# A change to a kernel

A Trainium2 kernel in Tile for eight cores. Each change is traced through the code before it is run; then its result is given, and at the end why.

## The inputs

From the reference program:

~~~python
kernel_name = 'mk_macaron_d1_jaxref_r4_16e6c2'
_drawn_inputs = setup_float32
def setup_float32(seed: int=0):
    np.random.seed(seed)
    _w = jnp.asarray
    def _L0_attn_setup():
        import jax, jax.numpy as jnp
        import numpy as np
        B, T, C = (4, 1024, 256)
        H = 16
        LS = 64
        EPS = 1e-06
        def rmsnorm(x, w):
            xf = x.astype(jnp.float32)
            y = xf * jax.lax.rsqrt(jnp.mean(xf * xf, axis=-1, keepdims=True) + EPS)
            return y.astype(x.dtype) * w
        key = jax.random.key(0)
        k1, k2, k3 = jax.random.split(key, 3)
        x = jax.random.normal(k1, (B, T, C), dtype=jnp.float32)
        w_qkv = jax.random.normal(k2, (C, 3 * C), dtype=jnp.float32) * (1.0 / np.sqrt(C))
        ln_w = jnp.ones((C,), dtype=jnp.float32)
        w_proj = jax.random.normal(k3, (C, C), dtype=jnp.float32) * (1.0 / np.sqrt(C))
        return {'x': x, 'w_qkv': w_qkv, 'ln_w': ln_w, 'w_proj': w_proj}
    _L0_attn_in = _L0_attn_setup()
    def _L0_ffn_setup():
        import jax, jax.numpy as jnp
        import numpy as np
        B, S, H = (4, 512, 256)
        E, K = (8, 2)
        I_R, I_S = (4 * H, 8 * H)
        CAP_FACTOR = 1.25
        SCALE = 1.0
        key = jax.random.key(0)
        ks = jax.random.split(key, 9)
        std = 0.02
        return {'x': jax.random.normal(ks[0], (B, S, H), jnp.float32), 'router_w': std * jax.random.normal(ks[1], (E, H), jnp.float32), 'rg': std * jax.random.normal(ks[2], (E, H, I_R), jnp.float32), 'ru': std * jax.random.normal(ks[3], (E, H, I_R), jnp.float32), 'rd': std * jax.random.normal(ks[4], (E, I_R, H), jnp.float32), 'sg': std * jax.random.normal(ks[5], (H, I_S), jnp.float32), 'su': std * jax.random.normal(ks[6], (H, I_S), jnp.float32), 'sd': std * jax.random.normal(ks[7], (I_S, H), jnp.float32)}
    _L0_ffn_in = _L0_ffn_setup()
    _d = {'L0_attn_x': _L0_attn_in['x'], 'L0_attn_w_qkv': _L0_attn_in['w_qkv'], 'L0_attn_ln_w': _L0_attn_in['ln_w'], 'L0_attn_w_proj': _L0_attn_in['w_proj'], 'L0_ffn_router_w': _L0_ffn_in['router_w'], 'L0_ffn_rg': _L0_ffn_in['rg'], 'L0_ffn_ru': _L0_ffn_in['ru'], 'L0_ffn_rd': _L0_ffn_in['rd'], 'L0_ffn_sg': _L0_ffn_in['sg'], 'L0_ffn_su': _L0_ffn_in['su'], 'L0_ffn_sd': _L0_ffn_in['sd']}
    _x0 = _d['L0_attn_x']
    _d['L0_attn_x'] = jax.random.normal(jax.random.fold_in(jax.random.key(0), 1), (2, 2048, 256), dtype=_x0.dtype)
    del _x0
    return _d
def setup_float32(seed=0):
    import zlib
    import numpy as np
    out = dict(_drawn_inputs(seed))
    spreads = {'L0_attn_ln_w': (1.0, 0.2)}
    factors = {'L0_ffn_router_w': 3.758, 'L0_ffn_rg': 3.293, 'L0_ffn_ru': 3.254, 'L0_ffn_rd': 3.248}
    for name, (base, spread) in spreads.items():
        noise = np.random.default_rng([zlib.crc32(name.encode()), seed]).standard_normal(out[name].shape)
        drawn = base * np.exp(spread * noise) if base else spread * noise
        out[name] = jnp.asarray(drawn.astype(out[name].dtype))
    for name, factor in factors.items():
        out[name] = (out[name] * factor).astype(out[name].dtype)
    return out
def setup_inputs():
    return {k: jnp.asarray(v).astype(jnp.bfloat16) for k, v in setup_float32(0).items()}
~~~

## The kernel

This version passes the check below. Parts that the changes do not touch are left out, as marked.

~~~python
from contextlib import nullcontext
import numpy as np
import ml_dtypes
import concourse.bass as bass
from concourse import mybir
from concourse.replica_groups import get_cc_xor_peer_info
F32 = mybir.dt.float32
BF = mybir.dt.bfloat16
FH = mybir.dt.float16
I32 = mybir.dt.int32
U32 = mybir.dt.uint32
ALU = mybir.AluOpType
ACTF = mybir.ActivationFunctionType
AX = mybir.AxisListType.X
GROUPS = [list(range(8))]
CORE = ("core_a", "core_b", "hbm")
EPS_LN = 1e-5
EPS_ATT = 1e-6
EPS_MOE = float(np.finfo(np.float32).eps)
NEG = -1e30
def input_shard_spec():
    return {
        "L0_attn_x": ("core_a", ("core_b", "hbm"), None),
        "L0_ffn_rg": (CORE, None, None),
        "L0_ffn_ru": (CORE, None, None),
        "L0_ffn_rd": (CORE, None, None),
    }
def _constants():
# ... lines 29 to 37 left out
    before = np.zeros((128, 15, 4, 8), np.float32)
# ... lines 39 to 47 left out
    causal = np.tile(causal1, (1, 8))
# ... lines 49 to 57 left out
    ca = np.concatenate([causal, basel.reshape(128, 1024), np.tile(caust, (1, 4))], axis=1).astype(
# ... lines 59 to 67 left out
    ebase = np.tile(640.0 * e8, 4)
# ... lines 69 to 78 left out
    ).astype(np.float32)
    return [np.ascontiguousarray(a) for a in (cb, ca, ch, cf)]
def kernel(tc, ins, outs):
    nc = tc.nc
# ... lines 83 to 95 left out
    ):
        pid = nc.vector.partition_id()
        xb = pp.tile([128, 4, 256], BF, name="xb")
        xv = x_in[0].rearrange("(t p) c -> p t c", p=128)
        nc.sync.dma_start(out=xb[:, 0:2], in_=xv[:, 0:2])
        nc.sync.dma_start(out=xb[:, 2:4], in_=xv[:, 2:4])
        cb = cp.tile([128, cb_np.shape[1]], BF, name="cb")
        nc.scalar.dma_start(out=cb[:], in_=cb_d[:, :])
        cf = cp.tile([128, cf_np.shape[1]], F32, name="cf")
        nc.scalar.dma_start(out=cf[:], in_=cf_d[:, :])
        ch = cp.tile([128, ch_np.shape[1]], FH, name="ch")
# ... lines 107 to 122 left out
        rw = cp.tile([8, 256], BF, name="rw")
        nc.sync.dma_start(out=rw[:], in_=ins["L0_ffn_router_w"][:, :])
        lnw = cp.tile([128, 2], BF, name="lnw")
        nc.scalar.dma_start(out=lnw[:], in_=ins["L0_attn_ln_w"].rearrange("(k p) -> p k", p=128))
        w_sg = wp.tile([128, 2, 2048], BF, name="w_sg")
        w_su = wp.tile([128, 2, 2048], BF, name="w_su")
        w_sd = wp.tile([128, 16, 256], BF, name="w_sd")
        w_rg = wp.tile([128, 2, 1024], BF, name="w_rg")
        w_ru = wp.tile([128, 2, 1024], BF, name="w_ru")
        w_rd = wp.tile([128, 8, 256], BF, name="w_rd")
        w_qkv = wp.tile([128, 2, 768], BF, name="w_qkv")
        w_pr = wp.tile([128, 2, 256], BF, name="w_pr")
        ca = cp.tile([128, ca_np.shape[1]], BF, name="ca")
# ... lines 136 to 140 left out
        for c in range(4):
            s = slice(c * 512, (c + 1) * 512)
            nc.sync.dma_start(out=w_sg[:, :, s], in_=sg_v[:, :, s])
            nc.sync.dma_start(out=w_su[:, :, s], in_=su_v[:, :, s])
        def hold(w, src):
            nc.gpsimd.tensor_copy(w[(slice(0, 1), 0, slice(0, 1))], src)
        def load_routed(src):
            for w, n in ((w_rg, "rg"), (w_ru, "ru"), (w_rd, "rd")):
                hold(w, src)
                nc.sync.dma_start(out=w[:], in_=ins["L0_ffn_" + n][0].rearrange("(k p) i -> p k i", p=128))
        def load_rest(src):
            hold(w_sd, src)
            nc.sync.dma_start(out=w_sd[:], in_=ins["L0_ffn_sd"].rearrange("(k p) i -> p k i", p=128))
            hold(w_qkv, src)
            nc.sync.dma_start(out=w_qkv[:], in_=ins["L0_attn_w_qkv"].rearrange("(k p) i -> p k i", p=128))
            hold(w_pr, src)
            nc.sync.dma_start(out=w_pr[:], in_=ins["L0_attn_w_proj"].rearrange("(k p) i -> p k i", p=128))
            nc.gpsimd.tensor_copy(ca[0:1, 0:1], src)
            nc.sync.dma_start(out=ca[:], in_=ca_d[:, :])
        scr = cp.tile([128, 1], F32, name="scr")
        zeros = cp.tile([128, 512], BF, name="zeros")
        nc.vector.memset(zeros[:], 0.0)
        def warm(n):
            wps = ps.tile([128, 512], F32, name="wps", tag="gu", bufs=6)
            for _ in range(n):
                nc.tensor.matmul(wps[:], zeros[:, 0:128], zeros[:], start=True, stop=True)
        nc.scalar.activation(scr[:], zeros[:, 0:1], ACTF.Silu)
        rwT = cp.tile([128, 2, 8], BF, name="rwT")
        rsum = cp.tile([128, 8], F32, name="rsum")
        osel = cp.tile([32, 4], BF, name="osel")
        before = cp.tile([32, 8, 32], BF, name="before")
        def router_setup():
            tp = ps.tile([128, 2, 8], BF, name="tp", tag="tp")
            for k in range(2):
                nc.tensor.transpose(tp[:, k, :], rw[:, k * 128 : (k + 1) * 128], ident[0:8, 0:8])
            nc.vector.tensor_copy(rwT[:], tp[:])
            rsp = ps.tile([128, 8], F32, name="rsp", tag="tp")
            for k in range(2):
                nc.tensor.matmul(rsp[:], ones, rwT[:, k, :], start=k == 0, stop=k == 1)
            nc.vector.tensor_copy(rsum[:], rsp[:])
        def core_setup():
            nc.vector.tensor_copy(osel[:], oselc[:, bass.ds(pid * 4, 4)])
            nc.vector.tensor_copy(
                before[:].rearrange("p c x -> p (c x)"), beforec[:, bass.ds((7 - pid) * 32, 256)]
            )
        iotaw = cp.tile([128, 128, 8], FH, name="iotaw")
        hmask = cp.tile([128, 2, 8, 64], FH, name="hmask")
        lnq = cp.tile([128, 2], F32, name="lnq")
        vbd = pp.tile([128, 4, 2, 8, 2, 17], FH, name="vbd")
        every = pp.tile([128, 4, 8, 256], BF, name="every")
        def late_setup():
            nc.vector.tensor_copy(iotaw[:], iota0.unsqueeze(2).broadcast_to((128, 128, 8)))
            with tc.issue_after(pows[-1].ins):
                nc.gpsimd.memset(vbd[:], 0.0)
                nc.gpsimd.memset(vbd[0:64, :, :, :, 0, 16:17], 1.0)
                nc.gpsimd.memset(vbd[64:128, :, :, :, 1, 16:17], 1.0)
            nc.vector.tensor_tensor(lnq[:], lnw[:], lnw[:], ALU.mult)
            nc.vector.tensor_scalar(lnq[:], lnq[:], 0.25, None, ALU.mult)
            for k in range(2):
                nc.vector.tensor_scalar(
                    hmask[:, k].rearrange("p h c -> p (h c)"), hmaskc, lnq[:, k : k + 1], None, ALU.mult
                )
# ... lines 203 to 207 left out
        def powm(out_ap, in_ap, n):
            with tc.high_priority():
                pows.append(nc.gpsimd.tensor_tensor(out_ap, in_ap, mhalf[:, 0:n], ALU.pow))
        def ln_stats(xt, mv, tiles):
            for t in tiles:
                st = wk.tile([128, 6], F32, name="st", tag="st", bufs=4)
                nc.vector.bn_stats(st[:], xt[:, t, :])
                nc.vector.bn_aggr(mv[:, t, :], st[:])
        def ln_rstd(mv, rstd, t0, n):
            ve = wk.tile([128, n], F32, name="ve", tag="ve%d" % n, bufs=4)
            nc.vector.tensor_scalar(ve[:], mv[:, t0 : t0 + n, 1], EPS_LN, None, ALU.add)
            powm(rstd[:, t0 : t0 + n], ve[:], n)
        def ln_apply(xt, xln, mv, rstd, t, eng):
            return eng.tensor_scalar(
                xln, xt[:, t, :], mv[:, t, 0:1], rstd[:, t : t + 1], ALU.subtract, ALU.mult
            )
        def transposed(xln, xlnT, t):
            tp = ps.tile([128, 2, 128], FH, name="tp", tag="tp")
            for k in range(2):
                nc.tensor.transpose(tp[:, k, :], xln[:, t, k * 128 : (k + 1) * 128], identh)
            nc.scalar.copy(xlnT[:, :, t * 128 : (t + 1) * 128], tp[:])
        def glu(w_g, w_u, k_it, rhsT, n, hT):
            for it in range(k_it):
                s = slice(it * 128, (it + 1) * 128)
                gu = ps.tile([128, 2, 256], F32, name="gu", tag="gu", bufs=6)
                for w, o in ((w_g, gu[:, 0, :n]), (w_u, gu[:, 1, :n])):
                    for k in range(2):
                        nc.tensor.matmul(o, w[:, k, s], rhsT[:, k, :n], start=k == 0, stop=k == 1)
                a = wk.tile([128, 512], F32, name="a", tag="silu", bufs=4)
                nc.scalar.activation(a[:, :n], gu[:, 0, :n], ACTF.Silu)
                last = nc.vector.tensor_tensor(hT[:, it, :n], gu[:, 1, :n], a[:, :n], ALU.mult)
            return last
        def ffn(layer, xt, xln, xlnT, mv, rstd, xraw=None, front=None, down_first=0):
            L = str(layer)
            rows = nc.dram_tensor("rows" + L, (128, 8, 1024), FH)
            eo = nc.dram_tensor("eo" + L, (8, 128, 1280), BF)
            b48 = (128, 4, 8)
            b248 = (128, 2, 4, 8)
            lg = wk.tile([128, 4, 8], F32, name="lg")
            mx = pp.tile([128, 4, 8], F32, name="mx", tag="mx")
            is01 = pp.tile([128, 2, 4, 8], F32, name="is01", tag="is01")
            selT = pp.tile([32, 128], BF, name="selT", tag="selT")
            selA = pp.tile([32, 8, 128], BF, name="selA", tag="selA")
            hS = pp.tile([128, 16, 512], BF, name="hS", tag="hS")
            xg = wk.tile([128, 5, 256], FH, name="xg")
            idx = wk.tile([128, 2, 4], I32, name="idx")
            wv = wk.tile([128, 2, 4], F32, name="wv")
            d = {}
            def router_logits():
                lp = ps.tile([128, 4, 8], F32, name="lp", tag="tp")
                for t in range(4):
                    ts = slice(t * 128, (t + 1) * 128)
                    for k in range(2):
                        src = xlnT if xraw is None else xraw
                        nc.tensor.matmul(lp[:, t, :], src[:, k, ts], rwT[:, k, :], start=k == 0, stop=k == 1)
                d["lp"] = lp
            def router_offset():
                mw = wk.tile([128, 4, 8], F32, name="mw")
                nc.vector.tensor_tensor(
                    mw[:], mv[:, :, 0:1].broadcast_to(b48), rsum[:].unsqueeze(1).broadcast_to(b48), ALU.mult
                )
                d["mw"] = mw
            def router_top2():
                if xraw is None:
                    nc.vector.tensor_copy(lg[:], d["lp"][:])
                else:
                    nc.vector.tensor_tensor(lg[:], d["lp"][:], d["mw"][:], ALU.subtract)
                mi = wk.tile([128, 4, 8], U32, name="mi")
                for t in range(4):
                    nc.vector.max(mx[:, t, :], lg[:, t, :])
                for t in range(4):
                    nc.vector.max_index(mi[:, t, :], mx[:, t, :], lg[:, t, :])
                nc.vector.tensor_tensor(
                    is01[:],
                    iota8.unsqueeze(1).unsqueeze(2).broadcast_to(b248),
                    mi[:, :, 0:2].rearrange("p t s -> p s t").unsqueeze(3).broadcast_to(b248),
                    ALU.is_equal,
                )
                sel = wk.tile([128, 4, 8], BF, name="sel")
                d["sel"] = sel
                nc.vector.tensor_tensor(sel[:], is01[:, 0], is01[:, 1], ALU.add)
            def selection_transposed():
                sel = d["sel"]
                sT = ps.tile([32, 128], F32, name="sT", tag="tp")
                nc.tensor.matmul(sT[:], sel[:].rearrange("p t e -> p (t e)"), ident, start=True, stop=True)
                nc.vector.tensor_copy(selT[:], sT[:])
            def send():
                with tc.collective(
                    replica_groups=GROUPS, shared_outs=[selA[:], rows[:, :, :]], sems=2, stream="sel"
                ) as cc:
                    inc = cc.remote_dma_broadcast_einops(
                        selA[:], selT[:], remote_sem=cc.sems[0], repeat="R p f -> S p R f"
                    )
                    inc2 = cc.remote_dma_broadcast_einops(
                        rows[:, :, :],
                        xln[:].rearrange("p t c -> p (t c)"),
                        remote_sem=cc.sems[1],
                        repeat="R p f -> S p R f",
                    )
                    cc.wait_inc(cc.sems[0], inc, acquire=[selA[:]])
                    cc.wait_inc(cc.sems[1], inc2, acquire=[rows[:, :, :]])
                if layer == 0:
                    load_routed(selA[0:1, 7, 0:1])
            def own_column():
                op = ps.tile([128, 8, 4], F32, name="op", tag="tp")
                for c in range(8):
                    nc.tensor.matmul(op[:, c, :], selA[:, c, :], osel[:], start=True, stop=True)
                own = wk.tile([128, 32], BF, name="own")
                nc.vector.tensor_copy(own[:], op[:].rearrange("p c t -> p (c t)"))
                d["own"] = own
            def own_places():
                own = d["own"]
                pp2 = ps.tile([128, 2, 32], F32, name="pp2", tag="tp")
                nc.tensor.matmul(pp2[:, 0, :], ones, own[:], start=True, stop=True)
                nc.tensor.matmul(pp2[:, 1, :], tri2, own[:], start=True, stop=True)
                scn = wk.tile([128, 32], F32, name="scn")
                nc.vector.tensor_tensor_scan(scn[:], scanm, pp2[:, 0, :], 0.0, ALU.mult, ALU.add)
                val = wk.tile([128, 32], I32, name="val")
                nc.vector.scalar_tensor_tensor(val[:], scn[:], 4095.0, pp2[:, 1, :], ALU.add, ALU.add)
                lo_i = wk.tile([128, 32], I32, name="lo_i")
                nc.vector.tensor_scalar(lo_i[:], val[:], 127, None, ALU.bitwise_and)
                hi = wk.tile([128, 32], I32, name="hi")
                nc.vector.tensor_scalar(hi[:], val[:], 7, None, ALU.arith_shift_right)
                lo = wk.tile([128, 32], FH, name="lo")
                nc.vector.tensor_copy(lo[:], lo_i[:])
                hoh = wk.tile([128, 5, 32], FH, name="hoh")
# ... lines 334 to 340 left out
                rh = wk.tile([128, 5, 32], FH, name="rh")
                nc.vector.tensor_tensor(rh[:], hoh[:], rowid.unsqueeze(1).broadcast_to(b532), ALU.mult)
                d["lo"], d["rh"] = lo, rh
                d["lp2"] = ps.tile([128, 5], F32, name="lp2", tag="tp")
            def one_hot(jb):
                oh = wk.tile([128, 128, 8], FH, name="oh", tag="oh", bufs=4)
                nc.vector.tensor_tensor(
                    oh[:],
                    iotaw[:],
                    d["lo"][:, jb * 8 : jb * 8 + 8].unsqueeze(1).broadcast_to((128, 128, 8)),
                    ALU.is_equal,
                )
                d["oh", jb] = oh
            def place(jb):
                for j in range(8 * jb, 8 * jb + 8):
                    nc.tensor.matmul(
                        d["lp2"][:], d["oh", jb][:, :, j % 8], d["rh"][:, :, j], start=j == 0, stop=j == 31
                    )
            def fetch():
                lst = wk.tile([128, 5], I32, name="lst")
                nc.vector.tensor_scalar(lst[:], d["lp2"][:], 2048.0, None, ALU.add)
                rows_v = rows[:, :, :].rearrange("p c (t f) -> (p c t) f", t=4)
                for i in range(5):
                    nc.gpsimd.indirect_dma_start(
                        out=xg[:, i, :],
                        out_offset=None,
                        in_=rows_v,
                        in_offset=bass.IndirectOffsetOnAxis(ap=lst[:, i : i + 1], axis=0),
                    )
                if layer == 0:
                    load_rest(xg[0:1, 4, 0:1])
            ua = {}
            def pe(it, c0=0, n=512):
                s = slice(it * 128, (it + 1) * 128)
                if n == 256:
                    gu = ps.tile([128, 2, 256], F32, name="gu", tag="gu", bufs=6)
                    g, u = gu[:, 0, :], gu[:, 1, :]
                else:
                    g = ps.tile([128, 512], F32, name="g", tag="gu", bufs=6)[:]
                    u = ps.tile([128, 512], F32, name="u", tag="gu", bufs=6)[:]
                for w, o in ((w_sg, g), (w_su, u)):
                    for k in range(2):
                        nc.tensor.matmul(o, w[:, k, s], xlnT[:, k, c0 : c0 + n], start=k == 0, stop=k == 1)
                a = wk.tile([128, 512], F32, name="a", tag="silu", bufs=4)
                nc.scalar.activation(a[:, :n], g, ACTF.Silu)
                ua[it, c0] = (u, a)
            def mul(it, c0=0, n=512):
                u, a = ua.pop((it, c0))
                nc.vector.scalar_tensor_tensor(hS[:, it, c0 : c0 + n], u, 0.5, a[:, :n], ALU.mult, ALU.mult)
            def token_scale():
                ms = wk.tile([128, 4], F32, name="ms")
                nc.vector.tensor_tensor(ms[:], rstd[:], rstd[:], ALU.mult)
                nc.vector.tensor_tensor(ms[:], ms[:], mv[:, :, 1], ALU.mult)
                nc.vector.tensor_scalar(ms[:], ms[:], EPS_MOE, None, ALU.add)
                r2 = wk.tile([128, 4], F32, name="r2")
                powm(r2[:], ms[:], 4)
                d["r2"] = r2
            def combine_weights():
                r2 = d["r2"]
                if xraw is not None:
                    nc.vector.tensor_tensor(r2[:], r2[:], rstd[:], ALU.mult)
                dd = wk.tile([128, 4], F32, name="dd")
                nc.vector.tensor_tensor(dd[:], mx[:, :, 0], mx[:, :, 1], ALU.subtract)
                nc.vector.tensor_tensor(dd[:], dd[:], r2[:], ALU.mult)
                th = wk.tile([128, 4], F32, name="th")
                nc.scalar.activation(th[:], dd[:], ACTF.Tanh, scale=0.5)
                hw = wk.tile([128, 2, 4], F32, name="hw")
                d["th"], d["hw"] = th, hw
            def carry():
                cap = ps.tile([32, 128], F32, name="cap", tag="tp")
                for c in range(8):
                    nc.tensor.matmul(cap[:], before[:, c, :], selA[:, c, :], start=c == 0, stop=c == 7)
                d["cap"] = cap
            def token_places():
                th, hw = d["th"], d["hw"]
                nc.vector.tensor_scalar(hw[:, 0], th[:], 0.25, 0.25, ALU.mult, ALU.add)
                nc.vector.tensor_scalar(hw[:, 1], th[:], -0.25, 0.25, ALU.mult, ALU.add)
                car = wk.tile([32, 1], F32, name="car")
                nc.vector.tensor_reduce(car[:], d["cap"][:], AX, ALU.add)
                posT = wk.tile([32, 128], F32, name="posT")
                nc.vector.tensor_tensor_scan(posT[:], onesf[0:32, :], selT[:], car[:], ALU.mult, ALU.add)
                posh = wk.tile([32, 128], FH, name="posh")
                nc.vector.tensor_scalar(posh[:], posT[:], -1.0, 1000.0, ALU.add, ALU.min)
                d["posh"] = posh
            def token_index():
                pt2 = ps.tile([128, 32], FH, name="pt2", tag="tp")
                nc.tensor.transpose(pt2[:], d["posh"][:], identh[0:32, 0:32])
                po = wk.tile([128, 32], I32, name="po")
                nc.vector.tensor_copy(po[:], pt2[:])
                hio = wk.tile([128, 32], I32, name="hio")
                nc.vector.tensor_scalar(hio[:], po[:], 7, None, ALU.arith_shift_right)
                va = wk.tile([128, 4, 8], F32, name="va")
                nc.vector.tensor_scalar(va[:].rearrange("p t e -> p (t e)"), po[:], 640.0, None, ALU.is_lt)
                r1 = wk.tile([128, 32], F32, name="r1")
                nc.vector.scalar_tensor_tensor(r1[:], hio[:], -639.0, ebase, ALU.mult, ALU.add)
                va2 = wk.tile([128, 2, 4, 8], F32, name="va2")
                nc.vector.tensor_tensor(va2[:], is01[:], va[:].unsqueeze(1).broadcast_to(b248), ALU.mult)
                ro = wk.tile([128, 4, 8], F32, name="ro")
                nc.vector.scalar_tensor_tensor(
                    ro[:].rearrange("p t e -> p (t e)"), po[:], 5.0, r1[:], ALU.mult, ALU.add
                )
                vs = wk.tile([128, 2, 4], F32, name="vs")
                nc.vector.tensor_reduce(vs[:], va2[:], AX, ALU.add)
                rr = wk.tile([128, 2, 4, 8], F32, name="rr")
                nc.vector.tensor_tensor(rr[:], va2[:], ro[:].unsqueeze(1).broadcast_to(b248), ALU.mult)
                nc.vector.tensor_tensor(wv[:], d["hw"][:], vs[:], ALU.mult)
                idxf = wk.tile([128, 2, 4], F32, name="idxf")
                nc.vector.tensor_reduce(idxf[:], rr[:], AX, ALU.add)
                nc.vector.tensor_copy(idx[:], idxf[:])
            ordered = tc.manual_schedule(engines={mybir.EngineType.PE, mybir.EngineType.DVE})
            with ordered:
                if layer == 0:
                    start, normalise, transpose = front
                    start()
                    router_offset()
                    router_logits()
                    warm(3)
                    normalise()
                    router_top2()
                    transpose()
                    selection_transposed()
                    send()
                    core_setup()
                    pe(0)
                    late_setup()
                    pe(1)
                    token_scale()
                    mul(0)
                    own_column()
                    pe(2)
                    mul(1)
                    own_places()
                    pe(3)
                    one_hot(0)
                    one_hot(1)
                    mul(2)
                    pe(4)
                    place(0)
                    place(1)
                    one_hot(2)
                    one_hot(3)
                    mul(3)
                    pe(5)
                    place(2)
                    place(3)
                    mul(4)
                    fetch()
                    for it in range(6, 16):
                        pe(it)
                        mul(it - 1)
                        if it == 8:
                            carry()
                        if it == 9:
                            combine_weights()
                        if it == 10:
                            token_places()
                    mul(15)
                else:
                    half = [(it, 0, 256) for it in range(16)] + [(it, 256, 256) for it in range(16)]
                    done = [0, 0]
                    def ahead(n, lag=3):
                        for _ in range(n):
                            pe(*half[done[0]])
                            done[0] += 1
                            behind(lag)
                    def behind(lag):
                        while done[1] < done[0] - lag:
                            mul(*half[done[1]])
                            done[1] += 1
                    ahead(6)
                    router_logits()
                    ahead(2)
                    router_top2()
                    ahead(2, 4)
                    selection_transposed()
                    send()
                    token_scale()
                    ahead(4)
                    own_column()
                    behind(2)
                    ahead(1)
                    own_places()
                    ahead(1)
                    one_hot(0)
                    one_hot(1)
                    ahead(2)
                    place(0)
                    place(1)
                    one_hot(2)
                    one_hot(3)
                    ahead(2)
                    place(2)
                    place(3)
                    behind(2)
                    fetch()
                    ahead(4, 2)
                    carry()
                    combine_weights()
                    ahead(2, 2)
                    token_places()
                    ahead(6, 1)
                    behind(0)
            acc = {}
            def down(t):
                dp = ps.tile([128, 256], F32, name="dp", tag="gu", bufs=6)
                acc[t] = dp
                if xraw is not None:
                    nc.tensor.matmul(dp[:], ident, xt[:, t, :], start=True, stop=False)
                for k in range(16):
                    nc.tensor.matmul(
                        dp[:],
                        hS[:, k, t * 128 : (t + 1) * 128],
                        w_sd[:, k, :],
                        start=k == 0 and xraw is None,
                        stop=False,
                    )
            for t in range(down_first):
                down(t)
            token_index()
            wdiag = pp.tile([128, 4, 2, 128], FH, name="wdiag", tag="wdiag")
            for t in range(4):
                for i in range(2):
                    nc.gpsimd.tensor_scalar(wdiag[:, t, i, :], identh, wv[:, i, t : t + 1], None, ALU.mult)
            eos = pp.tile([128, 5, 256], BF, name="eos", tag="eos")
            chunks = ((0, 2), (2, 2), (4, 1))
            with tc.collective(
                replica_groups=GROUPS, shared_outs=[eo[:, :, :]], sems=len(chunks), stream="eo"
            ) as cc:
                for ch_, (i0, ni) in enumerate(chunks):
                    n = ni * 128
                    xgT = wk.tile([128, 2, 256], FH, name="xgT", tag="xgT")
                    tp = ps.tile([128, 2, 256], FH, name="tp", tag="tp")
                    for i in range(ni):
                        for k in range(2):
                            nc.tensor.transpose(
                                tp[:, k, i * 128 : (i + 1) * 128],
                                xg[:, i0 + i, k * 128 : (k + 1) * 128],
                                identh,
                            )
                    nc.scalar.copy(xgT[:, :, :n], tp[:, :, :n])
                    hR = wk.tile([128, 8, 256], BF, name="hR", tag="hR")
                    last = glu(w_rg, w_ru, 8, xgT, n, hR)
                    for i in range(ni):
                        ep = ps.tile([128, 256], F32, name="ep", tag="gu", bufs=6)
                        for k in range(8):
                            nc.tensor.matmul(
                                ep[:], hR[:, k, i * 128 : (i + 1) * 128], w_rd[:, k, :], start=k == 0, stop=k == 7
                            )
                        nc.scalar.copy(eos[:, i0 + i, :], ep[:])
                    fs = slice(i0 * 256, (i0 + ni) * 256)
                    inc = cc.remote_dma_broadcast_einops(
                        eo[:, :, fs],
                        eos[:, i0 : i0 + ni, :].rearrange("p i f -> p (i f)"),
                        remote_sem=cc.sems[ch_],
                        repeat="R p f -> S R p f",
                    )
                    cc.wait_inc(cc.sems[ch_], inc, acquire=[eo[:, :, fs]])
            eo_v = eo[:, :, :].rearrange("e p (i f) -> (e p i) f", f=256)
            def gather(t):
                yg = wk.tile([128, 2, 256], BF, name="yg", tag="yg", bufs=4)
                for i in range(2):
                    nc.gpsimd.indirect_dma_start(
                        out=yg[:, i, :],
                        out_offset=None,
                        in_=eo_v,
                        in_offset=bass.IndirectOffsetOnAxis(ap=idx[:, i, t : t + 1], axis=0),
                    )
                return yg
            def combine(t, yg):
                for i in range(2):
                    nc.tensor.matmul(acc[t][:], wdiag[:, t, i, :], yg[:, i, :], start=False, stop=i == 1)
                return acc[t]
            return gather, combine, down
        def attention(t, xp, xt, xnew, mv, rstd):
            xl = wk.tile([128, 1, 256], FH, name="xl", bufs=4)
            st = wk.tile([128, 6], F32, name="st", tag="st", bufs=4)
            with tc.issue_after(applied[t - 1].ins) if t >= 2 else nullcontext():
                nc.vector.bn_stats(st[:], xp[:])
            nc.vector.bn_aggr(mv[:, t, :], st[:])
            nc.scalar.copy(xt[:, t, :], xp[:])
            if t == 0:
                nc.scalar.activation(scr[:], mv[:, t, 0:1], ACTF.Exp, scale=0.0)
            ln_rstd(mv, rstd, t, 1)
            pows_at[t] = pows[-1]
            yield
            applied[t] = ln_apply(xt, xl[:, 0, :], mv, rstd, t, nc.vector)
            tp = ps.tile([128, 2, 128], FH, name="tp", tag="tp")
            for k in range(2):
                nc.tensor.transpose(tp[:, k, :], xl[:, 0, k * 128 : (k + 1) * 128], identh)
            xT = wk.tile([128, 2, 256], FH, name="xT", bufs=4)
            nc.scalar.copy(
                xT[:].rearrange("p k (g r c) -> p (k g) r c", g=2, r=2),
                tp[:].rearrange("p k (g c) -> p (k g) c", g=2).unsqueeze(2).broadcast_to((128, 4, 2, 64)),
            )
            yield
            qk = ps.tile([128, 512], F32, name="qk", tag="gu", bufs=6)
            for k in range(2):
                nc.tensor.matmul(qk[:], xT[:, k, 64:192], w_qkv[:, k, 0:512], start=k == 0, stop=k == 1)
            ssq = wk.tile([128, 2], F32, name="ssq", bufs=4)
            sqj = wk.tile([128, 256], BF, name="sqj", bufs=4)
            for i in range(2):
                nc.scalar.activation(
                    sqj[:], qk[:, i * 256 : (i + 1) * 256], ACTF.Square, accum_out=ssq[:, i : i + 1]
                )
            rqk = wk.tile([128, 2], F32, name="rqk", bufs=4)
# ... lines 646 to 648 left out
            vp = ps.tile([128, 2, 256], F32, name="vp", tag="gu", bufs=6)
# ... lines 650 to 662 left out
            for hp in range(2):
                r = slice(64 * hp, 64 * hp + 64)
                nc.scalar.copy(
                    vbd[r, vb, :, :, hp, 0:16].rearrange("p g a d -> p (g a) d"), vv[r, :, hp, :]
                )
            yield
            qkn = wk.tile([128, 512], FH, name="qkn", bufs=3)
            nc.vector.tensor_scalar(qkn[:, 0:256], qk[:, 0:256], rqk[:, 0:1], None, ALU.mult)
            nc.scalar.activation(qkn[:, 256:512], qk[:, 256:512], ACTF.Copy, scale=rqk[:, 1:2])
            tq = ps.tile([128, 4, 128], FH, name="tq", tag="tp")
            for i in range(4):
                nc.tensor.transpose(tq[:, i, :], qkn[:, i * 128 : (i + 1) * 128], identh)
            qkT = wk.tile([128, 4, 128], FH, name="qkT", bufs=4)
            nc.scalar.copy(qkT[:], tq[:])
            yield
            kbd = wk.tile([128, 2, 2, 8, 64], FH, name="kbd", bufs=3)
            for k, gs, eng in ((0, slice(0, 2), nc.vector), (1, slice(0, 2), nc.vector)):
                shape = (128, gs.stop - gs.start, 8, 64)
                eng.tensor_tensor(
# ... lines 682 to 686 left out
            nm = wk.tile([128, 16], F32, name="nm", bufs=4)
            for k in range(2):
                S = ps.tile([128, 512], F32, name="S", tag="gu", bufs=6)
# ... lines 690 to 701 left out
                )
            yield
            nmb = wk.tile([128, 2, 16], BF, name="nmb", bufs=4)
            nc.vector.tensor_copy(nmb[:, 0, :], nm[:])
            nc.vector.tensor_tensor(nmb[:, 1, :], nm[:], nmb[:, 0, :], ALU.subtract)
            nt = ps.tile([128, 128], F32, name="nt", tag="tp")
# ... lines 708 to 711 left out
            PT = wk.tile([128, 8, 128], FH, name="PT", bufs=3)
            for k in range(2):
                ST = ps.tile([128, 4, 128], F32, name="ST", tag="gu", bufs=6)
                for a in range(4):
                    for g in range(2):
                        nc.tensor.matmul(
                            ST[:, a, 64 * g : 64 * g + 64],
                            kbd[:, k, g, 2 * a : 2 * a + 2, :].rearrange("p h c -> p (h c)"),
                            qkT[:, k, 64 * g : 64 * g + 64],
                            start=a == 0 and g == 0,
                            stop=False,
                            skip_group_check=True,
                        )
                for a in range(4):
                    nc.tensor.matmul(
                        ST[:, a, :], basel[:, 4 * k + a, :], baser[0:96, t, :], start=False, stop=True,
                        skip_group_check=True,
                    )
                nc.scalar.activation(PT[:, 4 * k : 4 * k + 4, :], ST[:], ACTF.Exp)
            yield
            if t == 3:
                nc.scalar.activation(scr[:], PT[:, 0, 0:1], ACTF.Silu)
                warm(2)
            yp = ps.tile([128, 8, 34], F32, name="yp", tag="gu", bufs=6)
            for a in range(8):
                for g in range(2):
                    nc.tensor.matmul(
                        yp[64 * g : 64 * g + 64, a, :],
                        PT[:, a, 64 * g : 64 * g + 64],
                        vbd[:, vb, g, a].rearrange("p h d -> p (h d)"),
                        start=True,
                        stop=True,
                    )
            ypv = yp[:].rearrange("p a (h d) -> p (a h) d", h=2)
            rec = wk.tile([128, 16], F32, name="rec", bufs=4)
            nc.vector.reciprocal(rec[:], ypv[:, :, 16])
            y = wk.tile([128, 16, 16], FH, name="y", bufs=4)
            nc.vector.tensor_tensor(
                y[:], ypv[:, :, 0:16], rec[:].unsqueeze(2).broadcast_to((128, 16, 16)), ALU.mult
            )
            yield
            if t >= 2:
                warm(2)
            ty = ps.tile([128, 2, 128], FH, name="ty", tag="tp")
            yf = y[:].rearrange("p h d -> p (h d)")
            for k in range(2):
                nc.tensor.transpose(ty[:, k, :], yf[:, k * 128 : (k + 1) * 128], identh)
            yT = wk.tile([128, 2, 128], FH, name="yT", bufs=4)
            nc.scalar.copy(yT[:], ty[:])
            op = ps.tile([128, 256], F32, name="op", tag="gu", bufs=6)
            for k in range(2):
                nc.tensor.matmul(op[:], yT[:, k, :], w_pr[:, k, :], start=k == 0, stop=k == 1)
            nc.vector.tensor_tensor(xnew[:, t, :], op[:], xt[:, t, :], ALU.add)
            yield
        def pipeline(gens, skew):
            live = [True] * len(gens)
            step = 0
            while any(live):
                for i, g in enumerate(gens):
                    if live[i] and step >= i * skew:
                        try:
                            next(g)
                        except StopIteration:
                            live[i] = False
                step += 1
        x1 = pp.tile([128, 4, 256], F32, name="x1")
        x2 = pp.tile([128, 4, 256], F32, name="x2")
        x3 = pp.tile([128, 4, 256], BF, name="x3")
        xln = [pp.tile([128, 4, 256], FH, name="xln%d" % i) for i in range(2)]
        xlnT = [pp.tile([128, 2, 512], FH, name="xlnT%d" % i) for i in range(2)]
        mv = [pp.tile([128, 4, 2], F32, name="mv%d" % i) for i in range(3)]
        rstd = [pp.tile([128, 4], F32, name="rstd%d" % i) for i in range(3)]
        xraw = pp.tile([128, 2, 512], BF, name="xraw")
        def start():
            warm(5)
            for h in range(2):
                ln_stats(xb, mv[0], range(2 * h, 2 * h + 2))
                ln_rstd(mv[0], rstd[0], 2 * h, 2)
            for t in range(4):
                tp = ps.tile([128, 2, 128], BF, name="tp", tag="tp")
                for k in range(2):
                    nc.tensor.transpose(tp[:, k, :], xb[:, t, k * 128 : (k + 1) * 128], ident)
                nc.scalar.copy(xraw[:, :, t * 128 : (t + 1) * 128], tp[:])
                if t % 2 == 1:
                    warm(3)
            router_setup()
            warm(3)
        def normalise0():
            for t in range(4):
                ln_apply(xb, xln[0][:, t, :], mv[0], rstd[0], t, nc.vector)
        def transposed0():
            for t in range(4):
                transposed(xln[0], xlnT[0], t)
        gather0, combine0, down0 = ffn(0, xb, xln[0], xlnT[0], mv[0], rstd[0], xraw, (start, normalise0, transposed0))
        x1p = {}
        yg0 = {t: gather0(t) for t in range(2)}
        with tc.manual_schedule(engines={mybir.EngineType.PE}):
            for t in range(3):
                down0(t)
            x1p[0] = combine0(0, yg0[0])
            down0(3)
            x1p[1] = combine0(1, yg0[1])
        def middle(t):
            if t >= 2:
                with tc.issue_after(pows_at[t - 2].ins), tc.issue_after(last_v[t - 2].ins):
                    x1p[t] = combine0(t, gather0(t))
            xp = x1p[t]
            yield from attention(t, xp, x1, x2, mv[1], rstd[1])
            ln_stats(x2, mv[2], [t])
            ln_rstd(mv[2], rstd[2], t, 1)
            yield
            ln_apply(x2, xln[1][:, t, :], mv[2], rstd[2], t, nc.vector)
            transposed(xln[1], xlnT[1], t)
        pipeline([middle(t) for t in range(4)], 1)
        gather1, combine1, down1 = ffn(1, x2, xln[1], xlnT[1], mv[2], rstd[2], down_first=2)
        ov = out.rearrange("b s c -> (b s) c").rearrange("(r t p) c -> p t r c", r=8, p=128)
        for t in range(2, 4):
            down1(t)
        with tc.collective(replica_groups=GROUPS, shared_outs=[every[:]], sems=4, stream="out") as cc:
            ygs = [gather1(t) for t in range(4)]
            for t in range(4):
                xp = combine1(t, ygs[t])
                nc.vector.tensor_tensor(x3[:, t, :], xp[:], x2[:, t, :], ALU.add)
            for arm in tc.SwitchCoreId([mybir.EngineType.Pool, mybir.EngineType.SP], n=256):
                rank = arm.logical % 8
                peer = get_cc_xor_peer_info(arm.logical, rank, node_id_4=arm.node_id_4)
                for t in range(4):
                    cc.remote_dma(
                        every[:, t, rank, :],
                        x3[:, t, :],
                        remote_sem=cc.sems[t],
                        pid=peer.peer_pid,
                        routing_id=peer.peer_routing_id,
                        dma_engine_mask=peer.peer_dma_mask,
                    )
                if rank == 0:
                    total = 0
                    for r in range(8):
                        src = get_cc_xor_peer_info(arm.logical + r, r, node_id_4=arm.node_id_4)
                        total += src.peer_dma_mask.bit_count()
                    for t in range(4):
                        cc.wait_inc(cc.sems[t], total, acquire=[every[:, t]])
                    for t in range(4):
                        nc.sync.dma_start(out=ov[:, t], in_=every[:, t])
~~~

## The check

Each version is built for the chip and then run in the instruction-level simulator with its race detector on. The run must end, and the outputs must be finite and agree with the reference within bounds. A version can fail by a data race, a semaphore race, a deadlock, NaN or inf, wrong values, a read of memory that it has not written, or a refusal by the build. The simulator fills memory that was never written with NaN and refuses most reads of bytes that still belong to an earlier tile. Tile gives a tile its slot at its first write; tiles of one tag take their slots in the order in which the code first writes them, while other ready work may be reordered; a deadlock over slots is found when the kernel is built.

## Change 1, to the kernel above

~~~diff
--- before.py
+++ after.py
@@ -447,6 +447,23 @@
                 idxf = wk.tile([128, 2, 4], F32, name="idxf")
                 nc.vector.tensor_reduce(idxf[:], rr[:], AX, ALU.add)
                 nc.vector.tensor_copy(idx[:], idxf[:])
+            half = [(it, 0, 256) for it in range(16)] + [(it, 256, 256) for it in range(16)]
+            done = [0, 0]
+            total = len(half)
+            def ahead(n, lag=3):
+                for _ in range(n):
+                    pe(*half[done[0]])
+                    done[0] += 1
+                    behind(lag)
+            def behind(lag):
+                while done[1] < done[0] - lag:
+                    mul(*half[done[1]])
+                    done[1] += 1
+            if layer == 1:
+                n = yield
+                while n:
+                    ahead(n, 2)
+                    n = yield
             ordered = tc.manual_schedule(engines={mybir.EngineType.PE, mybir.EngineType.DVE})
             with ordered:
                 if layer == 0:
@@ -464,7 +481,6 @@
                     pe(0)
                     late_setup()
                     pe(1)
-                    token_scale()
                     mul(0)
                     own_column()
                     pe(2)
@@ -488,33 +504,14 @@
                     for it in range(6, 16):
                         pe(it)
                         mul(it - 1)
-                        if it == 8:
-                            carry()
-                        if it == 9:
-                            combine_weights()
-                        if it == 10:
-                            token_places()
                     mul(15)
                 else:
-                    half = [(it, 0, 256) for it in range(16)] + [(it, 256, 256) for it in range(16)]
-                    done = [0, 0]
-                    def ahead(n, lag=3):
-                        for _ in range(n):
-                            pe(*half[done[0]])
-                            done[0] += 1
-                            behind(lag)
-                    def behind(lag):
-                        while done[1] < done[0] - lag:
-                            mul(*half[done[1]])
-                            done[1] += 1
-                    ahead(6)
                     router_logits()
                     ahead(2)
                     router_top2()
                     ahead(2, 4)
                     selection_transposed()
                     send()
-                    token_scale()
                     ahead(4)
                     own_column()
                     behind(2)
@@ -534,11 +531,7 @@
                     behind(2)
                     fetch()
                     ahead(4, 2)
-                    carry()
-                    combine_weights()
-                    ahead(2, 2)
-                    token_places()
-                    ahead(6, 1)
+                    ahead(total - done[0], 1)
                     behind(0)
             acc = {}
             def down(t):
@@ -556,6 +549,10 @@
                     )
             for t in range(down_first):
                 down(t)
+            token_scale()
+            carry()
+            combine_weights()
+            token_places()
             token_index()
             wdiag = pp.tile([128, 4, 2, 128], FH, name="wdiag", tag="wdiag")
             for t in range(4):
@@ -610,7 +607,7 @@
                 for i in range(2):
                     nc.tensor.matmul(acc[t][:], wdiag[:, t, i, :], yg[:, i, :], start=False, stop=i == 1)
                 return acc[t]
-            return gather, combine, down
+            yield gather, combine, down
         def attention(t, xp, xt, xnew, mv, rstd):
             xl = wk.tile([128, 1, 256], FH, name="xl", bufs=4)
             st = wk.tile([128, 6], F32, name="st", tag="st", bufs=4)
@@ -750,7 +747,9 @@
                 y[:], ypv[:, :, 0:16], rec[:].unsqueeze(2).broadcast_to((128, 16, 16)), ALU.mult
             )
             yield
-            if t >= 2:
+            if t == 3:
+                second.send(2)
+            elif t == 2:
                 warm(2)
             ty = ps.tile([128, 2, 128], FH, name="ty", tag="tp")
             yf = y[:].rearrange("p h d -> p (h d)")
@@ -762,6 +761,8 @@
             for k in range(2):
                 nc.tensor.matmul(op[:], yT[:, k, :], w_pr[:, k, :], start=k == 0, stop=k == 1)
             nc.vector.tensor_tensor(xnew[:, t, :], op[:], xt[:, t, :], ALU.add)
+            if t == 3:
+                second.send(2)
             yield
         def pipeline(gens, skew):
             live = [True] * len(gens)
@@ -802,7 +803,7 @@
         def transposed0():
             for t in range(4):
                 transposed(xln[0], xlnT[0], t)
-        gather0, combine0, down0 = ffn(0, xb, xln[0], xlnT[0], mv[0], rstd[0], xraw, (start, normalise0, transposed0))
+        gather0, combine0, down0 = next(ffn(0, xb, xln[0], xlnT[0], mv[0], rstd[0], xraw, (start, normalise0, transposed0)))
         x1p = {}
         yg0 = {t: gather0(t) for t in range(2)}
         with tc.manual_schedule(engines={mybir.EngineType.PE}):
@@ -811,6 +812,8 @@
             x1p[0] = combine0(0, yg0[0])
             down0(3)
             x1p[1] = combine0(1, yg0[1])
+        second = ffn(1, x2, xln[1], xlnT[1], mv[2], rstd[2], down_first=2)
+        next(second)
         def middle(t):
             if t >= 2:
                 with tc.issue_after(pows_at[t - 2].ins), tc.issue_after(last_v[t - 2].ins):
@@ -819,11 +822,13 @@
             yield from attention(t, xp, x1, x2, mv[1], rstd[1])
             ln_stats(x2, mv[2], [t])
             ln_rstd(mv[2], rstd[2], t, 1)
+            if t == 3:
+                second.send(3)
             yield
             ln_apply(x2, xln[1][:, t, :], mv[2], rstd[2], t, nc.vector)
             transposed(xln[1], xlnT[1], t)
         pipeline([middle(t) for t in range(4)], 1)
-        gather1, combine1, down1 = ffn(1, x2, xln[1], xlnT[1], mv[2], rstd[2], down_first=2)
+        gather1, combine1, down1 = second.send(0)
         ov = out.rearrange("b s c -> (b s) c").rearrange("(r t p) c -> p t r c", r=8, p=128)
         for t in range(2, 4):
             down1(t)
@@ -852,4 +857,6 @@
                     for t in range(4):
                         cc.wait_inc(cc.sems[t], total, acquire=[every[:, t]])
                     for t in range(4):
-                        nc.sync.dma_start(out=ov[:, t], in_=every[:, t])
+                        for h in range(2):
+                            rs = slice(4 * h, 4 * h + 4)
+                            nc.sync.dma_start(out=ov[:, t, rs], in_=every[:, t, rs])
~~~

### Trace

1. The hunks in the diff's order.
 - `half`, `done`, `ahead`, `behind` move to the body of `ffn`, `total` is added there, and layer 1 gets a loop `n = yield` / `ahead(n, 2)`. These touch tags `gu` (6 banks) and `silu` (4), and `hS`.
 - Layer 0's ordered block loses `token_scale`, `carry`, `combine_weights`, `token_places`.
 - Layer 1's ordered block loses the same four and `ahead(6)`. Its tail becomes `ahead(total - done[0], 1)`.
 - The four calls reappear after the `down_first` loop (tag `tp`, and `r2`, `hw`, `posh`).
 - `return gather, combine, down` becomes `yield`.
 - `attention` sends 2 in place of `warm(2)` at t=3, and sends 2 again after `xnew`.
 - Layer 0 is called through `next(...)`. `second` is created and primed before `middle`. `middle(3)` sends 3, and `send(0)` obtains layer 1's functions.
 - Each output DMA is split into two over the rank dimension.

2. Generator control. For layer 0 the `if layer == 1` block is skipped, so `next(ffn(0, ...))` runs to the final `yield` and returns the three functions. The temporary generator is then dropped at a `yield` that no `with` encloses, and the closures keep their cells. For layer 1, `next(second)` stops at the first `n = yield`. Values 2, 2 and 3 each run `ahead` and stop again. `send(0)` leaves `while n` and proceeds to the final tuple. `total` in `ffn` is local, distinct from the later `total = 0` in `kernel`. `second` is bound before `pipeline` calls `attention`.

3. Does `pe(0, 0, 256)` read `xlnT[1]` before it is written? It reads columns 0:256, written by `transposed` for t=0 and t=1. In `attention` the printed yields follow the power, `xT`, `vbd`, `qkT`, `nm`, `PT`, `y` and `xnew`. So segment 7 holds the first send, segment 8 `ln_stats`, and segment 9 `ln_apply` and `transposed`. With skew 1, token tile t runs segment s at step t+s. t=0 runs segment 9 at step 9; t=1 runs it at step 10. t=3 runs segment 7 at step 10 too, but `enumerate(gens)` visits 1 before 3. All four column blocks of the first half are traced before the send. A yield in a left-out line would precede `y` and shift every generator alike. The dependency is recorded as a read after a write.

4. Do all 32 halves run once, with their columns present? The sends give 2, 4, 7. The ordered block gives 9, 11, 15, 16, 17, 19, 21, 25, then `ahead(32 - 25, 1)` gives 32 and `behind(0)` drains. Early sends reach index 6 only, all with `c0` = 0. Index 16, the first with `c0` = 256, comes after `pipeline` has ended. All of `hS` is therefore written before `down(0)`.

5. Slots of `gu` in the overlap. Layer 0's `acc` banks are read in segment 0 of each `attention`, the last at step 3. `yp` of t=3 is read before segment 7. From step 10 the writes are pe0, pe1, `op`, pe2 followed by mul0, pe3 followed by mul1, then pe4 to pe6 followed by mul2 to mul4. At most three pairs and `op` are held, within six. Each `mul` needs only its own `u`, `a` and `hS`. No `mul` waits for a later `pe`.

6. Slots inside the ordered block, where PE and DVE order is fixed. Entry has done = [7, 5].
 - pe7 leaves 5, 6, 7 open; pe8 is followed by mul5.
 - Then `router_top2`, pe9 with no mul, and pe10 followed by mul6.
 - At pe10 the open set is 6, 7, 8, 9, 10, so five `gu` banks of six.
 - `silu` has four slots, so the Silu of pe10 waits for mul6. On DVE, mul6 stands after `router_top2` and does not need pe10's result, so it can run.
 - Later trips: pe11 drains mul7 and mul8; at 25 the drained count is 23; the end is [32, 32]. No cycle appears.

7. Is a layer-0 tile overwritten because `second` is primed early? The `tile()` calls for `idx`, `wv`, `lg`, `xg`, `selA`, `hS` now precede `gather0(2)` and `gather0(3)`, which read layer 0's `idx`. A slot is taken at the first write. Layer 1's `idx` is first written in `token_index`, after the pipeline. `hS` of layer 1 is first written by mul0 at step 10, while `down0(3)`, the last reader of layer 0's `hS`, was traced before `next(second)`. The slot's release depends on those readers.

8. The moved calls: producers and consumers. `token_scale` writes `r2`, `combine_weights` reads it and writes `d["th"]`, `d["hw"]`; `carry` writes `cap`; `token_places` reads these and writes `posh`; `token_index` reads `posh` and `hw` next. The order of calls satisfies every read. `before` comes from `core_setup`, `selA` from `send`, `mv[2]` and `rstd[2]` from the pipeline. `cap` is a `tp` tile whose reader, `tensor_reduce`, is traced before `pt2`, and `lp2` was already read in `fetch`. Leaving the manual block removes a fixed order, not the tracked dependencies. `late_setup` reads `pows[-1]` before either position of `token_scale`, so its edge is unchanged; `pows_at[t]` is taken right after its own `ln_rstd`.

9. Remote writes into `selA`. Layer 0's `carry` reads `selA` later than before, but is still traced before layer 1's `send`, whose `shared_outs=[selA[:], ...]` names the new tile. The collective's ready signal follows the old tile's release, so a peer cannot write during that read.

10. PSUM groups in the early `pe`. `g` and `u` share a bank, and the Trainium skill's PSUM page says that `first_mm` clears the bits of the whole bank, not the data. The two `g` matmuls finish accumulating before `u` starts, so only completed data lies under the clear. ScalarE's read of `g` against the write of `u` is a same-bank pair, which Tile orders within one tensor.

11. Dropping `warm(2)` at t=3 removes only matmuls into `wps`, which nothing reads. Silu and Tanh now interleave differently; the ScalarE page says that the table load is placed before an activation needing another set, so values hold.

12. The output split: `every[:, t, rs]` and `ov[:, t, rs]` are both [128, 4, 256], with h=0 and h=1 covering ranks 0:4 and 4:8. The partition stays in dim 0. All four `wait_inc` calls acquire `every[:, t]` before either half is read.

13. `_constants` and `own_places` are partly left out, but the diff changes neither. The riskiest new access is the first early `pe` reading `xlnT[1][:, :, 0:256]` at step 10; `for i, g in enumerate(gens)` closes it by running `transposed` for t=1 first. The slot counts in steps 5 and 6 close as well. The forecast is that the version passes.

Verdict before the run: it passes the check (chance of passing: 87 in 100).

### Result

The version passed the check.

## Why change 1 passed

A near version read memory that it had not written, or went out of bounds:

~~~text
concourse.bass_interp.WorkerFailure: Worker process crashed during simulation: 1 (exit code 1), 2 (exit code 1), 3 (exit code 1), 4 (exit code 1), 5 (exit code 1), 6 (exit code 1), 7 (exit code 1), 8 (exit code 1)
Worker 1 raised RuntimeError: Attempt to read data for sbuf tensor xlnT1_160 (id: 38) accessed memory that's partially uninitialized
(The other workers' errors are in this exception's `raised`, and on stderr.)
~~~

From that version to this one:

~~~diff
--- before.py
+++ after.py
@@ -740,6 +740,4 @@
                         stop=True,
                     )
-            if t == 3:
-                second.send(2)
             ypv = yp[:].rearrange("p a (h d) -> p (a h) d", h=2)
             rec = wk.tile([128, 16], F32, name="rec", bufs=4)
@@ -750,5 +748,7 @@
             )
             yield
-            if t >= 2:
+            if t == 3:
+                second.send(2)
+            elif t == 2:
                 warm(2)
             ty = ps.tile([128, 2, 128], FH, name="ty", tag="tp")
~~~

The weakest point is the first early `pe(0, 0, 256)`: its matmuls read `xlnT[:, k, c0 : c0 + n]`, columns 0:256 of layer 1's `xlnT`, which `transposed` fills 128 columns per token tile. Tile tracks dependencies in the order in which the code traces accesses, so both blocks must be written before the `send`.

Numbering the segments between yields from 0, `y` is made in segment 6, `ty` and `xnew` in segment 7, and `transposed` runs in segment 9. `pipeline` with skew 1 runs segment s of tile t at step t + s. The change places `second.send(2)` in tile 3's segment 7, which is step 10. Tile 1's segment 9 is also step 10, and `for i, g in enumerate(gens)` visits 1 before 3, so columns 0:256 are written. The first half needs no others.

The near version sent after the `yp` matmuls, in segment 6, step 9. There only tile 0's columns 0:128 had been written, and 128:256 came a step later. The message names `xlnT1_160`, "partially uninitialized", which fits half of the read; it does not name the instruction, likely a matmul of `pe(0)`. The whole difference is that the send moves past that `yield`, where it also takes the place of tile 3's `warm(2)`, whose matmuls into `wps` nothing reads. The rule comes from the code's trace order; the message confirms it.

On a chip. No chip run of this version is shown, and a pass in the simulator leaves that open.

The trace in hindsight. The forecast was right. Step 3 decided it, and step 13 named the same access and the same `enumerate(gens)` line. Recounted, the halves run 2, 4, 7, then 9, 11, 15, 16, 17, 19, 21, 25, 32; the ordered block is entered at [7, 5], and 23 are drained at 25. All agree with the trace. The "four column blocks" of step 3 holds only if the two `k` planes are counted apart: by columns, the first half is two blocks of 128, from tiles 0 and 1. Step 9 rested on a guess: that the "ready signal follows the old tile's release" is not in the printed code, and the pass shows only that the simulator found no fault. Step 3 covered left-out lines by arguing that a yield there shifts all tiles alike. The result settles the slot doubts of steps 5 and 6 for the build and the simulator.

To carry over. When work that reads a tile filled block by block is injected into a skewed generator pipeline, count the step and visiting order of each block's writer against the exact columns that the injected read takes.
